# A change to a kernel

A Trainium2 kernel in raw Bass. Each change is traced through the code before it is run; then its result is given, and at the end why.

## The inputs

The reference program's inputs, by name, type and shape:

~~~text
x: float32 [4, 1024, 256]
ctx_768: float32 [4, 77, 192]
mask_BxS2_bk0: bool [4, 77]
L0_xattn_ln_x_g: float32 [192]
L0_xattn_ln_x_b: float32 [192]
L0_xattn_ln_l_g: float32 [256]
L0_xattn_ln_l_b: float32 [256]
L0_xattn_qn_g: float32 [64]
L0_xattn_kn_g: float32 [64]
L0_xattn_Wq: float32 [256, 256]
L0_xattn_Wkv: float32 [512, 192]
L0_xattn_Wlkv: float32 [512, 256]
L0_xattn_Wo: float32 [256, 256]
L0_xattn_bo: float32 [256]
L0_ffn_gate_w: float32 [64, 256]
L0_ffn_gate_bias: float32 [64]
L0_ffn_w_gate: float32 [64, 256, 128]
L0_ffn_w_up: float32 [64, 256, 128]
L0_ffn_w_down: float32 [64, 128, 256]
~~~

## The kernel

This version passes the check below. Parts that the changes do not touch are left out, as marked.

~~~python
from contextlib import ExitStack
import numpy as np
import concourse.bass as bass
from concourse import mybir
F32 = mybir.dt.float32
F32R = mybir.dt.float32r
BF16 = mybir.dt.bfloat16
U32 = mybir.dt.uint32
I32 = mybir.dt.int32
U8 = mybir.dt.uint8
ALU = mybir.AluOpType
ACT = mybir.ActivationFunctionType
AX = mybir.AxisListType
P = 128
B, S, D = 4, 1024, 256
NCTX, DCTX = 77, 192
H, DH = 4, 64
TPB = S // P
QT = 4
QW = QT * P
NKT = TPB + 1
NCP = NCTX + 1
NK = S + NCP
STEPS = [(0, 1), (2, 3), (4, 5), (6, 7), (8,)]
VW = DH + 1
E, TOPK, G, TG, CAP = 64, 8, 8, 4, 256
EG = E // G
I = 128
ROUTE_SCALE = 2.5
NTOK = B * S
DUMP = CAP
ROW = D + 1 + E
LN_EPS = 1e-5
RMS_EPS = 1e-8
BIG = 1e30
MAGIC = 0x5F3759DF
SIDE = 3
RING = 8
class Plan:
    def __init__(self, first, second, keys, route0, route1):
        self.tasks = []
        self.units = []
        self.steps = []
        self.blocks = []
        self.first, self.second, self.keys = first, second, keys
        self.route0, self.route1 = route0, route1
        key_tasks = self.key_tasks() if keys else []
        if first:
            self.maxes(1, 0)
            route = self.route_tasks(0)
            if keys:
                self.add("stats")
            for h in range(H):
                mine = self.mix(self.part(route, [0, 16, 24, 31, 31], h),
                                self.part(key_tasks, [0, 2, 12, 23, 28], h))
                if h == 0:
                    mine = [("idle",)] * 14 + mine
                if h + 1 < H:
                    self.block(1, h, self.mix(mine, self.max_tasks(1, h + 1)))
                else:
                    self.block(1, h, mine + (self.max_tasks(0, 0) if second else []))
        else:
            if keys:
                self.add("stats")
            for t in key_tasks:
                self.add(*t)
            if second:
                self.maxes(0, 0)
        route = self.route_tasks(1)
        if route1 == "project":
            route = [t for t in route if t[0] in ("proj", "store")]
        elif route1 == "rest":
            route = [t for t in route if t[0] not in ("proj", "store")]
        if not route1:
            route = []
        if second:
            for h in range(H):
                mine = self.part(route, [0, 14, 25, 31, 31], h)
                self.block(0, h, self.mix(mine, self.max_tasks(0, h + 1) if h + 1 < H else []))
        else:
            for t in route:
                self.add(*t)
    def part(self, tasks, cuts, h):
        n = len(tasks)
        return tasks[n * cuts[h] // cuts[-1]:n * cuts[h + 1] // cuts[-1]]
    def mix(self, a, b):
        out, i, j = [], 0, 0
        while i < len(a) or j < len(b):
            if j >= len(b) or (i < len(a) and i * len(b) <= j * len(a)):
                out.append(a[i])
                i += 1
            else:
                out.append(b[j])
                j += 1
        return out
    def add(self, kind, *args):
        if kind in ("ln_turn", "qk", "v", "q_turn", "k_turn", "max", "max_ctx", "qb", "proj", "hn_turn", "logits",
                    "pos"):
            self.units.append((kind, *args))
        if kind == "scores":
            self.steps.append(args)
            if args[2] == 0:
                self.blocks.append(args[:2])
        self.tasks.append((kind, *args))
    def key_tasks(self):
        out = [("z", 0), ("z", 1), ("ln_turn", 0)]
        behind = []
        for j in range(NKT):
            for t in (("qk", j), ("v", j), ("ln_turn", j + 1)):
                if t[0] == "ln_turn":
                    if j + 2 < NKT:
                        out.append(("z", j + 2))
                    if j + 1 == NKT:
                        continue
                out.append(t)
                for _ in range(2):
                    if behind:
                        out.append(behind.pop(0))
            if j % 2 == 1 or j == NKT - 1:
                pair = j // 2
                behind += [("rs", pair), ("norm", pair), ("hi", pair), ("lo", pair)]
                for k in range(2 * pair, j + 1):
                    if k < TPB:
                        behind.append(("q_turn", k))
                    behind.append(("k_turn", k))
        return out + behind + [("kv_done",)]
    def max_tasks(self, x, h):
        out = [("max", x, h, t, half) for t in range(QT) for half in range(2)]
        return out + [("max_ctx", x, h), ("neg", x, h), ("qb", x, h)]
    def maxes(self, x, h):
        for t in self.max_tasks(x, h):
            self.add(*t)
    def route_tasks(self, x):
        out = [("proj", x, t, h) for t in range(QT) for h in range(H)]
        out += [("store", x), ("hn_scale", x), ("hn", x, 0)]
        for t in range(QT):
            out.append(("hn_turn", x, t))
            if t + 1 < QT:
                out.append(("hn", x, t + 1))
            out.append(("logits", x, t))
        return out + [("gates", x), ("groups", x), ("best", x), ("pos", x), ("slots", x), ("weights", x),
                      ("scatter", x)]
    def block(self, x, h, side):
        side = list(side)
        n = len(STEPS)
        self.add("scores", x, h, 0)
        done = 0
        slots = 2 * n - 1
        at = 0
        for s in range(n):
            for kind in ("scores", "values"):
                if kind == "scores":
                    if s + 1 >= n:
                        continue
                    self.add("scores", x, h, s + 1)
                else:
                    self.add("values", x, h, s)
                at += 1
                upto = len(side) * at // slots
                for t in side[done:upto]:
                    self.add(*t)
                done = upto
        self.add("o_copy", x, h)
def build(nc, a, out):
    with ExitStack() as ctx:
        def sem(name):
            return ctx.enter_context(nc.semaphore(name))
        slot_rows = nc.dram_tensor("slot_rows", [E * CAP, ROW], F32).ap()
        odd_sum = nc.dram_tensor("odd_sum", [NTOK + DUMP, D], F32).ap()
        first_sem = sem("loaded")
        s = {"loaded": first_sem}
        names = ["const_made", "rows_free", "vec_step", "pool_step", "x_loaded", "xres_loaded", "xres_based", "ctx_loaded",
                 "mask_loaded", "mask_made", "stats_done", "z_made", "unit_full", "emptied_act", "emptied_vec",
                 "summed", "normed", "hi_made", "lo_made", "head_copied0", "head_copied1", "head_copied2", "head_copied3", "neg_made", "scores_full", "probs_made",
                 "values_done", "o_copied", "x2_stored", "hn_scaled", "hn_made", "sel_made", "slots_made",
                 "rows_made",
                 *[f"w_loaded{n}" for n in range(RING)], *[f"x_in{n}" for n in range(RING)],
                 "rows_turned", "turned_copied", "gate_up", "silu_made", "h_made", "y_full", "y_made", "add_done"]
        for n in names:
            s[n] = sem(n)
        last = s[names[-1]]
        scattered, added, filled = sem("scattered"), [sem("added_even"), sem("added_odd")], sem("filled")
        def fresh():
            nc.all_engine_barrier(sems_to_clear=range(first_sem.num, last.num + 1))
        with ExitStack() as p1:
            phase1(nc, a, out, slot_rows, odd_sum, s, scattered, filled, fresh, p1)
        with ExitStack() as p2:
            phase2(nc, a, out, slot_rows, odd_sum, s, added, fresh, p2)
def rsqrt(v, link, x, shifted, y, t):
    link(v.tensor_scalar(shifted, x.bitcast(U32), 1, None, ALU.logical_shift_right))
    link(v.tensor_scalar(y.bitcast(I32), shifted, -1.0, float(MAGIC), ALU.mult, ALU.add))
    for _ in range(3):
        link(v.scalar_tensor_tensor(t, y, -0.5, y, ALU.mult, ALU.mult))
        link(v.tensor_tensor(t, t, x, ALU.mult))
        link(v.scalar_tensor_tensor(y, t, 1.5, y, ALU.add, ALU.mult))
def phase1(nc, a, out, slot_rows, odd_sum, s, scattered, filled, fresh, ctx):
    def sb(name, shape, dt=F32):
        return ctx.enter_context(nc.sbuf_tensor(name, shape, dt))
# ... lines 199 to 209 left out
    tri = sb("tri", [P, P], BF16)
    ones = sb("ones_b", [P, P], BF16)
    one_row = sb("one_row", [1, P], F32R)
    slot_base = sb("slot_base", [P, E])
    group_no = sb("group_no", [P, G])
    token_id = sb("token_id", [P, TPB])
    K = sb("K", [P, H, NK], F32R)
    Kb = sb("Kb", [VW, H, NK], F32R)
    Kn = sb("Kn", [P, H, NK], F32R)
    V = sb("V", [P, H, NKT, VW])
    Vn = sb("Vn", [P, H, NKT, VW])
    Q = [sb("Q0", [P, H, QW], F32R), sb("Q1", [P, H, QW], F32R)]
    Q1n = sb("Q1n", [P, H, QW], F32R)
    QL = [sb("QL0", [P, H, QT, VW]), sb("QL1", [P, H, QT, VW])]
# ... lines 224 to 236 left out
    st_v, st_y, st_t, st_r = (sb(n, [P, NKT]) for n in ("st_v", "st_y", "st_t", "st_r"))
    st_i = sb("st_i", [P, NKT], U32)
    ln_s, ln_nb = sb("ln_s", [P, NKT]), sb("ln_nb", [P, NKT])
    z = sb("z", [P, 2, D])
    lnT = sb("lnT", [P, 2, 2, P])
    raw = sb("raw", [P, 4, 2 * H, DH])
    sq = sb("sq", [P, 2, 2 * H, DH])
    NR = 2 * 2 * H
    rs_v, rs_y, rs_t = (sb(n, [P, 2, NR]) for n in ("rs_v", "rs_y", "rs_t"))
    rs_i = sb("rs_i", [P, 2, NR], U32)
    st = sb("st", [P, 2, 2 * H, 2 * DH])
    mp = sb("mp", [P, QT, 3])
    mx = sb("mx", [P, QT])
    bnC, mvC = sb("bnC", [P, QT, 6]), sb("mvC", [P, QT, 2])
    c_v, c_y, c_t, c_nb = (sb(n, [P, QT]) for n in ("c_v", "c_y", "c_t", "c_nb"))
    c_i = sb("c_i", [P, QT], U32)
    rden = sb("rden", [P, 1])
    rows = [sb("rows0", [P, QT, ROW]), sb("rows1", [P, QT, ROW])]
    hnT = sb("hnT", [P, 2, 2, P])
    th = sb("th", [P, QT, E])
    sc, sfc, rep, sel, wsel, key = (sb(n, [P, QT, E]) for n in ("sc", "sfc", "rep", "sel", "wsel", "key"))
    g8 = sb("g8", [P, QT, G, 8])
    gs, gmask, pen = (sb(n, [P, QT, G]) for n in ("gs", "gmask", "pen"))
    gm8, v8, k8, adj = (sb(n, [P, QT, 8]) for n in ("gm8", "v8", "k8", "adj"))
    gi = sb("gi", [P, QT, 8], U32)
    gif = sb("gif", [P, QT, 8])
    geq = sb("geq", [P, QT, G, TG])
    selb = sb("selb", [P, QT, E], BF16)
    carry = sb("carry", [P, QT + 1, E], BF16)
    wden = sb("wden", [P, QT])
    not_full = sb("not_full", [P, 1], I32)
    slot_idx = [sb("slot_idx0", [P, QT, 8], U32), sb("slot_idx1", [P, QT, 8], U32)]
    ps_s = ctx.enter_context(nc.psum_tensor("ps_s", [P, 2, 2, QW], F32))
    ps_o = ctx.enter_context(nc.psum_tensor("ps_o", [P, QW], F32))
    ps_u = ctx.enter_context(nc.psum_tensor("ps_u", [P, SIDE, 512], F32))
    setup(nc, a, out, slot_rows, s, locals())
    main = locals()
    fresh()
    attend(nc, a, out, slot_rows, odd_sum, s, scattered, filled, main, Plan(False, True, True, False, False), -1)
    fresh()
    with nc.Fori(0, B - 1) as b:
        attend(nc, a, out, slot_rows, odd_sum, s, scattered, filled, main, Plan(True, True, True, True, True), b)
        fresh()
    attend(nc, a, out, slot_rows, odd_sum, s, scattered, filled, main, Plan(True, False, False, True, "project"), B - 1)
    fresh()
    not_full = count_full(nc, s, main)
    fresh()
    with nc.If(not_full > 0):
        attend(nc, a, out, slot_rows, odd_sum, s, scattered, filled, main, Plan(False, False, False, False, "rest"), B - 1)
        fresh()
def count_full(nc, s, m):
    counts, few = m["ps_u"][:, 0, 0:E], m["wden"]
    with nc.Block() as block:
        @block.tensor
        def _(pe):
            pe.matmul(counts, m["ones"][:], m["carry"][:, 0, :], start=True, stop=True).then_inc(s["unit_full"], 1)
        @block.vector
        def _(v):
            v.wait_ge(s["unit_full"], 1)
            v.tensor_scalar(m["key"][:, 0, :], counts, float(CAP), None, ALU.is_lt).then_inc(s["vec_step"], 1)
            v.wait_ge(s["vec_step"], 1)
            v.tensor_reduce(few[:, 0:1], m["key"][:, 0, :], AX.X, ALU.add).then_inc(s["vec_step"], 1)
            v.wait_ge(s["vec_step"], 2)
            v.tensor_copy(m["not_full"][:], few[:, 0:1])
    return nc.values_load(m["not_full"][0:1, 0:1], min_val=0, max_val=E)
def setup(nc, a, out, slot_rows, s, m):
    with ExitStack() as ctx:
        empty = m["rows"][0][:, 0:2, :]
        ctx.enter_context(nc.allow_non_contiguous_dma(reason="small constants"))
        with nc.Block() as block:
            LOADS = 11
            @block.sync
            def _(sp):
                for dst, src in ((m["wqkv"], a["wqkv"]), (m["wkvx"], a["wkvx"]), (m["gate"], a["gate"]),
                                 (m["ln_g"], a["ln_g"]), (m["ln_b"], a["ln_b"]), (m["lx_g"], a["lx_g"]),
                                 (m["lx_b"], a["lx_b"])):
                    sp.dma_start(dst[:], src).then_inc(s["loaded"], 16)
                sp.dma_start(m["gate_bias"][:], a["gate_bias"].to_broadcast([P, E])).then_inc(s["loaded"], 16)
                sp.dma_start(m["bo"][:], a["bo"].to_broadcast([P, D])).then_inc(s["loaded"], 16)
                sp.dma_start(m["qk_g"][:], a["qk_g"].to_broadcast([P, 2 * DH])).then_inc(s["loaded"], 16)
                sp.wait_ge(s["const_made"], 2)
                sp.dma_start(m["wo"][0:DH, :, 0:D], a["wo"]).then_inc(s["loaded"], 16)
                sp.wait_ge(s["loaded"], 16 * LOADS)
            @block.gpsimd
            def _(pool):
                n = 0
                def link(ins):
                    nonlocal n
                    n += 1
                    ins.then_inc(s["pool_step"], 1)
                    pool.wait_ge(s["pool_step"], n)
                link(pool.memset(m["wo"][:], 0.0))
                pool.memset(m["wo"][DH:VW, :, D:D + 1], 1.0).then_inc(s["const_made"], 2)
                pool.wait_ge(s["const_made"], 2)
                link(pool.memset(empty, 0.0))
                link(pool.iota(empty[:, :, D:D + 1], pattern=[[P, 2], [0, 1]], base=NTOK, channel_multiplier=1,
                               allow_small_or_imprecise_dtypes=True))
                link(pool.memset(m["ident"][:], 0.0))
                link(pool.affine_select(out=m["ident"][:], in_=m["ident"][:], compare_op=ALU.not_equal, fill=1.0,
                                        base=0, pattern=[[-1, P]], channel_multiplier=1))
                link(pool.memset(m["ones"][:], 1.0))
                link(pool.affine_select(out=m["tri"][:], in_=m["ones"][:], compare_op=ALU.is_gt, fill=0.0,
                                        base=0, pattern=[[1, P]], channel_multiplier=-1))
                link(pool.iota(m["slot_base"][:], pattern=[[CAP, E]], base=1, channel_multiplier=0,
                               allow_small_or_imprecise_dtypes=True))
                link(pool.iota(m["group_no"][:], pattern=[[1, G]], base=0, channel_multiplier=0,
                               allow_small_or_imprecise_dtypes=True))
                link(pool.iota(m["token_id"][:], pattern=[[P, TPB]], base=0, channel_multiplier=1,
                               allow_small_or_imprecise_dtypes=True))
            @block.vector
            def _(v):
                v.memset(m["one_row"][:].bitcast(F32), 1.0)
                v.memset(m["Kb"][DH:VW, :, :].bitcast(F32), 1.0)
                v.memset(m["V"][:], 1.0)
                v.memset(m["Vn"][:], 1.0)
                v.memset(m["mv"][:], 1.0)
                v.memset(m["raw"][:], 1.0)
                v.memset(m["sq"][:], 1.0)
                v.memset(m["carry"][:], 0.0)
                v.memset(m["QL1n"][:], 0.0)
                v.memset(m["rows"][1][:], 0.0)
                v.memset(m["slot_idx"][1][:], 1 << 20)
                v.memset(m["Kn"][:].bitcast(F32), 0.0)
                v.memset(m["K"][:, :, NK - 1:NK].bitcast(F32), 0.0)
                v.memset(m["mask_row"][:].bitcast(F32), -BIG)
                v.wait_ge(s["loaded"], 16 * LOADS)
                for h in range(H):
                    v.scalar_tensor_tensor(m["gam"][:, h, :], m["qk_g"][:, 0:DH], DH ** -0.5,
                                           m["qk_g"][:, DH:2 * DH], ALU.mult, ALU.mult)
def attend(nc, a, out, slot_rows, odd_sum, s, scattered, filled, m, plan, b):
    K, Kb, Kn, V, Vn, Q, Q1n, QL, QL1n = (m[n] for n in ("K", "Kb", "Kn", "V", "Vn", "Q", "Q1n", "QL", "QL1n"))
    ps_s, ps_o, ps_u, probs, oT, qbT = (m[n] for n in ("ps_s", "ps_o", "ps_u", "probs", "oT", "qbT"))
    ident, lnT, z, st, raw, sq = (m[n] for n in ("ident", "lnT", "z", "st", "raw", "sq"))
    xin, xres, rows, hnT = (m[n] for n in ("xin", "xres", "rows", "hnT"))
    QUAD_SCATTERS = 16 * QT * TOPK
    def unit_owner(u):
        return "vec" if u[0] in ("max", "max_ctx", "proj", "pos") else "act"
# ... lines 374 to 380 left out
    def bank(u):
        return ps_u[:, unit_no[u] % SIDE, :]
    def wait_full(eng, u):
        eng.wait_ge(s["unit_full"], unit_no[u] + 1)
    def count_empty(u):
        return sum(unit_owner(w) == unit_owner(u) for w in units[:unit_no[u] + 1])
    def wait_empty(eng, u):
        eng.wait_ge(s["emptied_" + unit_owner(u)], count_empty(u))
    def rows_of(j):
        return P if j < TPB else NCTX
    def q_place(j):
        return (Q[0], QL[0], j) if j < QT else (Q1n, QL1n, j - QT)
    x_dram = a["x"].rearrange("(b t p) d -> b p t d", b=B, p=P)
    out_dram = out[0:NTOK, :].rearrange("(b t p) d -> b p t d", b=B, p=P)
    def of_batch(ap, n):
        return ap[n] if isinstance(n, int) else ap[bass.ds(n, 1)][0]
    with nc.Block() as block:
        @block.sync
        def _(sp):
            if plan.keys:
                sp.dma_start(xin[:], of_batch(x_dram, b + 1)).then_inc(s["x_loaded"], 16)
                sp.dma_start(m["xctx"][:], of_batch(a["ctx"], b + 1)).then_inc(s["ctx_loaded"], 16)
            n_mask = 0
            for use, i, n in ((plan.first, 0, b), (plan.second, 1, b + 1)):
                if use:
                    n_mask += 2
                    sp.dma_start(m["mask_u8"][:, i:i + 1], of_batch(a["mask_col"], n)).then_inc(s["mask_loaded"], 16)
                    sp.dma_start(m["mask_row8"][:, i, :], of_batch(a["mask_row"], n)).then_inc(s["mask_loaded"], 16)
            def load_residual(x):
                sp.dma_start(xres[:], of_batch(x_dram, b)[:, QT * x:QT * x + QT, :]).then_inc(s["xres_loaded"], 16)
            if plan.route0:
                load_residual(0)
            if plan.keys and not plan.first:
                zero = rows[1][:, 0:2, 0:D]
                sp.dma_start(slot_rows.rearrange("(e p t) r -> p e (t r)", p=P, t=2),
                             rows[0][:, 0:2, :].rearrange("p t r -> p (t r)").unsqueeze(1).to_broadcast(
                                 [P, E, 2 * ROW])).then_inc(filled, 16)
                sp.dma_start(out[NTOK:NTOK + DUMP, :].rearrange("(p t) d -> p t d", t=2), zero).then_inc(filled, 16)
                sp.dma_start(odd_sum.rearrange("(p t) d -> p t d", p=P),
                             rows[1][:, 0:1, 0:D].to_broadcast([P, (NTOK + DUMP) // P, D])).then_inc(filled, 16)
            def copy_head(h):
                for dst, src in ((K[:, h, :], Kn[:, h, :]), (Kb[0:DH, h, :], Kn[0:DH, h, :]),
                                 (V[:, h, :, :], Vn[:, h, :, :]), (Q[1][:, h, :], Q1n[:, h, :]),
                                 (QL[1][:, h, :, :], QL1n[:, h, :, :])):
                    sp.dma_start(dst.bitcast(F32), src.bitcast(F32)).then_inc(s[f"head_copied{h}"], 16)
            def keys_made():
                wait_empty(sp, ("k_turn", NKT - 1))
                sp.wait_ge(s["lo_made"], (NKT + 1) // 2)
            stored = 0
            for t in plan.tasks:
                if t[0] == "kv_done":
                    keys_made()
                    if not plan.first:
                        for h in range(H):
                            copy_head(h)
                if t[0] == "o_copy" and t[1] == 1 and plan.second:
                    if t[2] == 0:
                        keys_made()
                    sp.wait_ge(s["values_done"], len(STEPS) * (block_no[t[1:]] + 1))
                    copy_head(t[2])
                if t[0] == "store":
                    stored += 1
                    x = t[1]
                    wait_empty(sp, ("proj", x, QT - 1, H - 1))
                    sp.dma_start(of_batch(out_dram, b)[:, QT * x:QT * x + QT, :], xres[:]).then_inc(s["x2_stored"], 16)
                if t == ("logits", 0, QT - 1):
                    sp.wait_ge(s["x2_stored"], 16)
                    sp.wait_ge(s["hn_made"], QT)
                    load_residual(1)
            if stored:
                sp.wait_ge(s["x2_stored"], 16 * stored)
            if plan.keys and not plan.first:
                sp.wait_ge(filled, 16 * 3)
        @block.gpsimd
        def _(pool):
            n = 0
            def add_bias(x):
                pool.wait_ge(s["xres_loaded"], 16 * (x + 1))
                for j in range(QT):
                    pool.tensor_tensor(xres[:, j, :], xres[:, j, :], m["bo"][:], ALU.add).then_inc(s["xres_based"], 1)
                    pool.wait_ge(s["xres_based"], QT * x + j + 1)
            def scatter(x):
                for q in range(QT):
                    for k in range(TOPK):
                        pool.indirect_dma_start(
                            out=slot_rows, out_offset=bass.IndirectOffsetOnAxis(
                                ap=m["slot_idx"][x][:, q, k:k + 1], axis=0),
                            in_=rows[x][:, q, :], in_offset=None, bounds_check=E * CAP - 1,
                            oob_is_err=False).then_inc(scattered, 16)
            if plan.route0:
                add_bias(0)
                scatter(1)
                pool.wait_ge(scattered, b * (2 * QUAD_SCATTERS) + QUAD_SCATTERS)
                pool.sem_inc(s["rows_free"], 1)
            for t in plan.tasks:
                if t[0] == "scatter" and (t[1] == 0 or not plan.second):
                    n += 1
                    pool.wait_ge(s["slots_made"], n)
                    pool.wait_ge(s["rows_made"], n)
                    pool.wait_ge(s["hn_made"], QT * n)
                    scatter(t[1])
                if t == ("logits", 0, QT - 1):
                    add_bias(1)
        @block.tensor
        def _(pe):
            def free_bank(u):
                if unit_no[u] >= SIDE:
                    wait_empty(pe, units[unit_no[u] - SIDE])
            for t in plan.tasks:
# ... lines 490 to 492 left out
                if kind == "ln_turn":
# ... lines 494 to 496 left out
                    for c in range(2):
                        i = pe.transpose(bank(t)[0:w, c * P:c * P + rj], z[0:rj, j % 2, c * w:(c + 1) * w],
                                         ident[0:rj, 0:rj])
                    i.then_inc(s["unit_full"], 1)
                elif kind in ("qk", "v"):
                    j = t[1]
                    rj = rows_of(j)
                    wait_empty(pe, ("ln_turn", j))
                    w = P if j < TPB else DCTX // 2
                    if kind == "qk":
# ... lines 507 to 509 left out
                    for c in range(2):
# ... lines 511 to 514 left out
                        i = pe.matmul(dst, lnT[0:w, j % 2, c, 0:rj], rhs, start=(c == 0), stop=(c == 1))
                    i.then_inc(s["unit_full"], 1)
                elif kind in ("q_turn", "k_turn"):
                    j = t[1]
# ... lines 519 to 523 left out
                    for h in range(H):
                        i = pe.transpose(bank(t)[:, h * P:h * P + rj], st[0:rj, j % 2, h0 + h, :], ident[0:rj, 0:rj])
                    i.then_inc(s["unit_full"], 1)
                elif kind in ("max", "max_ctx", "qb"):
                    x, h = t[1:3]
                    keys = K if x == 1 else Kn
                    if x == 0:
                        wait_empty(pe, ("k_turn", NKT - 1))
                    if kind == "max":
                        tile, half = t[3:5]
                        i = pe.matmul(bank(t)[:, :], Q[x][:, h, tile * P:(tile + 1) * P],
                                      keys[:, h, half * 512:(half + 1) * 512], start=True, stop=True)
                    elif kind == "max_ctx":
                        pe.wait_ge(s["mask_made"], 4 if plan.first and plan.second else 2)
                        pe.matmul(bank(t)[:, 0:QT * NCP], m["one_row"][:],
                                  m["mask_row"][:, 1 - x, :, :].rearrange("o q k -> o (q k)"), start=True, stop=False,
                                  skip_group_check=True)
                        for tile in range(QT):
                            i = pe.matmul(bank(t)[:, tile * NCP:(tile + 1) * NCP],
                                          Q[x][:, h, tile * P:(tile + 1) * P], keys[:, h, S:NK],
                                          start=False, stop=(tile == QT - 1), skip_group_check=True)
                    else:
                        pe.wait_ge(s["neg_made"], max_no[(x, h)] + 1)
                        for tile in range(QT):
                            i = pe.transpose(bank(t)[0:VW, tile * P:(tile + 1) * P], QL[x][:, h, tile, :], ident[:])
                    i.then_inc(s["unit_full"], 1)
                elif kind == "scores":
                    x, h, st_ = t[1:]
                    n = step_no[t[1:]]
                    wait_empty(pe, ("qb", x, h))
                    if x == 0:
                        pe.wait_ge(s[f"head_copied{h}"], 16 * 5)
                    if n >= 2:
                        pe.wait_ge(s["probs_made"], n - 1)
                    for i_kt, kt in enumerate(STEPS[st_]):
                        rk = rows_of(kt)
                        dst = ps_s[0:rk, n % 2, i_kt, :]
                        pe.matmul(dst, K[:, h, kt * P:kt * P + rk], Q[x][:, h, :], start=True, stop=False)
                        i = pe.matmul(dst, Kb[:, h, kt * P:kt * P + rk], qbT[max_no[(x, h)] % 2][:],
                                      start=False, stop=True)
                    i.then_inc(s["scores_full"], 1)
                elif kind == "values":
                    x, h, st_ = t[1:]
                    n = step_no[t[1:]]
                    pe.wait_ge(s["probs_made"], n + 1)
                    if st_ == 0 and block_no[(x, h)] >= 1:
                        pe.wait_ge(s["o_copied"], block_no[(x, h)])
                    for i_kt, kt in enumerate(STEPS[st_]):
                        rk = rows_of(kt)
                        i = pe.matmul(ps_o[0:VW, :], V[0:rk, h, kt, :], probs[0:rk, n % 2, i_kt, :],
                                      start=(kt == 0), stop=(kt == NKT - 1))
                    i.then_inc(s["values_done"], 1)
                elif kind == "proj":
                    x, tile, h = t[1:]
                    if x == 1:
                        pe.wait_ge(s["o_copied"], H)
                    i = pe.matmul(bank(t)[:, 0:D + 1], oT[x][:, h, tile * P:(tile + 1) * P], m["wo"][:, h, :],
                                  start=True, stop=True)
                    i.then_inc(s["unit_full"], 1)
                elif kind == "hn_turn":
                    x, tile = t[1:]
                    n = [u for u in units if u[0] == "hn_turn"].index(t)
                    pe.wait_ge(s["hn_made"], n + 1)
                    for c in range(2):
                        i = pe.transpose(bank(t)[:, c * P:(c + 1) * P], rows[x][:, tile, c * P:(c + 1) * P], ident[:])
                    i.then_inc(s["unit_full"], 1)
                elif kind == "logits":
                    n = logit_units.index(t)
                    wait_empty(pe, ("hn_turn",) + t[1:])
                    for c in range(2):
                        i = pe.matmul(bank(t)[:, 0:E], hnT[:, n % 2, c, :], m["gate"][:, c, :],
                                      start=(c == 0), stop=(c == 1))
                    i.then_inc(s["unit_full"], 1)
                elif kind == "pos":
                    n = [u for u in units if u[0] == "pos"].index(t)
                    pe.wait_ge(s["sel_made"], n + 1)
                    for tile in range(QT):
                        dst = bank(t)[:, tile * E:(tile + 1) * E]
                        pe.matmul(dst, m["tri"][:], m["selb"][:, tile, :], start=(tile == 0), stop=False,
                                  skip_group_check=True)
                        i = pe.matmul(dst, m["ones"][:], m["carry"][:, tile, :], start=False, stop=(tile == QT - 1),
                                      skip_group_check=True)
                    i.then_inc(s["unit_full"], 1)
        @block.scalar
        def _(act):
            for t in plan.tasks:
                kind = t[0]
                if kind in ("ln_turn", "qk", "v", "q_turn", "k_turn", "qb", "hn_turn", "logits"):
                    wait_full(act, t)
                if kind == "z":
# ... lines 614 to 616 left out
                    if j >= 2:
                        wait_full(act, ("ln_turn", j - 2))
                    src = xin[:, j, :] if j < TPB else m["xctx"][:]
                    act.activation(z[0:rj, j % 2, 0:w], src, ACT.Identity, scale=m["ln_s"][0:rj, j:j + 1],
                                   bias=m["ln_nb"][0:rj, j:j + 1]).then_inc(s["z_made"], 1)
                elif kind == "ln_turn":
                    j = t[1]
                    rj = rows_of(j)
# ... lines 625 to 648 left out
                elif kind == "hi":
# ... lines 650 to 652 left out
                    if pair >= 1:
                        wait_full(act, ("k_turn", 2 * pair - 1))
                    a0 = 2 * (pair % 2)
                    act.activation(st[:, 0:n, :, 0:DH].bitcast(F32R), raw[:, a0:a0 + n, :, :], ACT.Copy)
# ... lines 657 to 670 left out
                elif kind == "qb":
                    x, h = t[1:]
                    n = max_no[(x, h)]
                    if n >= 2:
                        act.wait_ge(s["scores_full"], step_no[blocks[n - 2] + (len(STEPS) - 1,)] + 1)
                    act.activation(qbT[n % 2][:], bank(t)[0:VW, :], ACT.Copy).then_inc(s["emptied_act"], 1)
                elif kind == "scores":
# ... lines 678 to 685 left out
                    else:
                        act.wait_ge(s["mask_made"], 4 if plan.first and plan.second else 2)
                        act.activation(probs[0:NCTX, n % 2, 0, :], ps_s[0:NCTX, n % 2, 0, :], ACT.Exp,
                                       bias=m["mask_bias"][:, 1 - x:2 - x]).then_inc(s["probs_made"], 1)
                elif kind == "o_copy":
                    x, h = t[1:]
                    n = block_no[(x, h)]
                    act.wait_ge(s["values_done"], len(STEPS) * (n + 1))
                    act.activation(oT[x][:, h, :], ps_o[0:VW, :], ACT.Copy).then_inc(s["o_copied"], 1)
                elif kind == "hn":
                    x, tile = t[1:]
# ... lines 697 to 717 left out
        def _(v):
            n_vec = 0
            def link(ins):
                nonlocal n_vec
                n_vec += 1
                ins.then_inc(s["vec_step"], 1)
                v.wait_ge(s["vec_step"], n_vec)
            made = 0
            for use, i in ((plan.first, 0), (plan.second, 1)):
                if use:
                    v.wait_ge(s["mask_loaded"], 64 if plan.first and plan.second else 32)
                    v.tensor_scalar(m["mask_bias"][:, i:i + 1], m["mask_u8"][:, i:i + 1], BIG, -BIG, ALU.mult,
                                    ALU.add).then_inc(s["mask_made"], 1)
# ... lines 731 to 734 left out
            for t in plan.tasks:
# ... lines 736 to 759 left out
                elif kind == "v":
                    j = t[1]
                    wait_empty(v, ("qk", j))
                    at = 2 * H * (j % 2)
                    v.tensor_reduce(m["rs_v"][:, j // 2 % 2, at:at + 2 * H], sq[:, j % 2, :, :], AX.X, ALU.add
# ... lines 765 to 794 left out
                elif kind == "max_ctx":
                    v.tensor_reduce(m["mp"][:, :, 2:3], bank(t)[:, 0:QT * NCP].rearrange("p (q k) -> p q k", q=QT),
                                    AX.X, ALU.max).then_inc(s["emptied_vec"], 1)
                elif kind == "neg":
                    x, h = t[1:]
                    wait_empty(v, ("max_ctx", x, h))
                    link(v.tensor_reduce(m["mx"][:], m["mp"][:], AX.X, ALU.max))
                    v.tensor_scalar(QL[x][:, h, :, DH:VW], m["mx"][:].unsqueeze(2), -1.0, None, ALU.mult
# ... lines 803 to 821 left out
                elif kind == "gates":
# ... lines 823 to 825 left out
                    if x == 1 and plan.route0:
                        v.wait_ge(s["rows_free"], 1)
                    wait_empty(v, ("logits", x, QT - 1))
                    link(v.tensor_scalar(sc[:], th[:], 1.0, 0.5, ALU.add, ALU.mult))
                    link(v.tensor_tensor(sfc[:], sc[:], m["gate_bias"][:].unsqueeze(1).to_broadcast([P, QT, E]),
# ... lines 831 to 864 left out
                        link(v.tensor_tensor(m["carry"][:, q + 1, :], m["carry"][:, q, :], m["selb"][:, q, :],
                                             ALU.add))
                    v.tensor_tensor(m["carry"][:, QT, :], m["carry"][:, QT - 1, :], m["selb"][:, QT - 1, :], ALU.add
                                    ).then_inc(s["sel_made"], 1)
# ... lines 869 to 871 left out
                    link(v.tensor_reduce(m["wden"][:], m["wsel"][:], AX.X, ALU.add))
                    link(v.tensor_scalar(m["wden"][:], m["wden"][:], 1e-20, None, ALU.add))
# ... lines 874 to 890 left out
                elif kind == "slots":
                    x = t[1]
                    key = m["key"]
                    wait_empty(v, ("pos", x))
                    v.wait_ge(s["sel_made"], n_quad)
                    link(v.tensor_copy(m["carry"][:, 0, :], m["carry"][:, QT, :]))
# ... lines 897 to 903 left out
def phase2(nc, a, out, slot_rows, odd_sum, s, added, fresh, ctx):
    def sb(name, shape, dt=F32):
        return ctx.enter_context(nc.sbuf_tensor(name, shape, dt))
    START = RING
# ... lines 908 to 915 left out
    ps_x = ctx.enter_context(nc.psum_tensor("ps_x", [P, 2, 2, CAP], F32))
    ps_g = ctx.enter_context(nc.psum_tensor("ps_g", [P, 2, 2, CAP], F32))
    ps_y = ctx.enter_context(nc.psum_tensor("ps_y", [P, 2, 2, D], F32))
    rows_dram = slot_rows.rearrange("(e p t) r -> e p t r", p=P, t=2)
    PASSES = E // RING - 1
    def steps(eng, first, step):
        with eng.Fori(0, PASSES) as it:
            for r in range(RING):
                step(first + r, it)
        for c in range(first + RING * PASSES, E):
            step(c, 0)
    def at(c, it, n=0, k=1):
        return k * (c + n) + (it * (k * RING) if not isinstance(it, int) else 0)
    with nc.Block() as block:
        @block.sync
        def _(sp):
            def load(c, it):
                r = c % RING
                e = at(c, it)
                sp.dma_start(w[:, r, :], a["wexp"][e] if isinstance(e, int) else a["wexp"][bass.ds(e, 1)][0]
                             ).then_inc(s[f"w_loaded{r}"], 16)
                sp.dma_start(xr[:, r, :, :], rows_dram[e] if isinstance(e, int) else rows_dram[bass.ds(e, 1)][0]
                             ).then_inc(s[f"x_in{r}"], 16)
            def reload(c, it):
                sp.wait_ge(s["y_full"], at(c, it, 1 - RING + START))
                sp.wait_ge(s["y_made"], at(c, it, 1 - RING + START))
                load(c, it)
            for c in range(RING):
                load(c, 0)
            steps(sp, RING, reload)
        @block.tensor
        def _(pe):
            def turn(c, it):
                pe.wait_ge(s[f"x_in{c % RING}"], 16 * (c // RING + 1) + (it * 16 if not isinstance(it, int) else 0))
                pe.wait_ge(s["turned_copied"], at(c, it, START - 1))
                for k in range(2):
                    for t in range(2):
                        i = pe.transpose(ps_x[:, c % 2, k, t * P:(t + 1) * P],
                                         xr[:, c % RING, t, k * P:(k + 1) * P], ident[:])
                i.then_inc(s["rows_turned"], 1)
            def gate_up(c, it):
                pe.wait_ge(s[f"w_loaded{c % RING}"], 16 * (c // RING + 1) + (it * 16 if not isinstance(it, int) else 0))
                pe.wait_ge(s["turned_copied"], at(c, it, START + 1))
                pe.wait_ge(s["h_made"], at(c, it, START - 1))
                for part in range(2):
                    for k in range(2):
                        o = (2 * part + k) * I
                        i = pe.matmul(ps_g[:, c % 2, part, :], w[:, c % RING, o:o + I], xT[:, c % 2, k, :],
                                      start=(k == 0), stop=(k == 1))
                i.then_inc(s["gate_up"], 1)
            def down(c, it):
                pe.wait_ge(s["h_made"], at(c, it, START + 1))
                pe.wait_ge(s["y_made"], at(c, it, START - 1))
                for t in range(2):
                    i = pe.matmul(ps_y[:, c % 2, t, :], hid[:, c % 2, t * P:(t + 1) * P],
                                  w[:, c % RING, 4 * I:4 * I + D], start=True, stop=True)
                i.then_inc(s["y_full"], 1)
            pe.sem_inc(s["gate_up"], START)
            pe.sem_inc(s["y_full"], START)
            pe.wait_ge(s["const_made"], 1)
            turn(0, 0)
            turn(1, 0)
            gate_up(0, 0)
            def step(c, it):
                if c < E - 1:
                    turn(c + 1, it)
                gate_up(c, it)
                down(c - 1, it)
            steps(pe, 1, step)
            down(E - 1, 0)
        @block.scalar
        def _(act):
            def copy(c, it):
                act.wait_ge(s["rows_turned"], at(c, it, 1))
                act.wait_ge(s["gate_up"], at(c, it, START - 1))
                act.activation(xT[:, c % 2, :, :], ps_x[:, c % 2, :, :], ACT.Copy).then_inc(s["turned_copied"], 1)
            def gate(c, it):
                act.wait_ge(s["gate_up"], at(c, it, START + 1))
                act.wait_ge(s["h_made"], at(c, it, START - 1))
                act.activation(silu[:, c % 2, :], ps_g[:, c % 2, 0, :], ACT.Silu).then_inc(s["silu_made"], 1)
            act.sem_inc(s["turned_copied"], START)
            copy(0, 0)
            copy(1, 0)
            gate(0, 0)
            def step(c, it):
                if c < E - 1:
                    copy(c + 1, it)
                gate(c, it)
            steps(act, 1, step)
        @block.vector
        def _(v):
            def hidden(c, it):
                v.wait_ge(s["silu_made"], at(c, it, 1))
                v.wait_ge(s["y_full"], at(c, it, START - 1))
                v.tensor_tensor(hid[:, c % 2, :], silu[:, c % 2, :], ps_g[:, c % 2, 1, :], ALU.mult
                                ).then_inc(s["h_made"], 1)
            def weigh(c, it):
                r = c % RING
                v.wait_ge(s["y_full"], at(c, it, START + 1))
                v.wait_ge(s["add_done"], at(c, it, START - RING + 1))
                for t in range(2):
                    col = at(c, it, D + 1)
                    v.tensor_scalar(y[:, r, t, :], ps_y[:, c % 2, t, :],
                                    xr[:, r, t, col:col + 1] if isinstance(col, int) else xr[:, r, t, bass.ds(col, 1)],
                                    None, ALU.mult)
                v.tensor_copy(ids[:, r, :].unsqueeze(2), xr[:, r, :, D:D + 1]).then_inc(s["y_made"], 1)
            v.sem_inc(s["h_made"], START)
            v.sem_inc(s["y_made"], START)
            hidden(0, 0)
            def step(c, it):
                hidden(c, it)
                weigh(c - 1, it)
            steps(v, 1, step)
            weigh(E - 1, 0)
        @block.gpsimd
        def _(pool):
            def add(c, it):
                r = c % RING
                for t in range(2):
                    pool.indirect_dma_start(
                        out=(out, odd_sum)[c % 2], out_offset=bass.IndirectOffsetOnAxis(ap=ids[:, r, t:t + 1], axis=0),
                        in_=y[:, r, t, :], in_offset=None, bounds_check=NTOK + DUMP - 1, oob_is_err=True,
                        compute_op=ALU.add).then_inc(added[c % 2], 16)
            def step(c, it):
                pool.wait_ge(s["y_made"], at(c, it, START + 1))
                pool.wait_ge(added[c % 2], 32 * (c // 2) + (it * (16 * RING) if not isinstance(it, int) else 0))
                pool.sem_inc(s["add_done"], 1)
                add(c, it)
            pool.memset(ident[:], 0.0).then_inc(s["pool_step"], 1)
            pool.wait_ge(s["pool_step"], 1)
            pool.affine_select(out=ident[:], in_=ident[:], compare_op=ALU.not_equal, fill=1.0,
                               base=0, pattern=[[-1, P]], channel_multiplier=1).then_inc(s["const_made"], 1)
            pool.sem_inc(s["add_done"], START)
            for c in range(2):
                pool.wait_ge(s["y_made"], at(c, 0, START + 1))
                add(c, 0)
            steps(pool, 2, step)
            for parity in range(2):
                pool.wait_ge(added[parity], 16 * E)
    fresh()
    join(nc, out, odd_sum, s, ctx)
def join(nc, out, odd_sum, s, ctx):
    PARTS, BUFS, T = 8, 4, NTOK // P // 8
    even = ctx.enter_context(nc.sbuf_tensor("even_rows", [P, BUFS, T, D], F32))
    odd = ctx.enter_context(nc.sbuf_tensor("odd_rows", [P, BUFS, T, D], F32))
# ... lines 1061 to 1064 left out
        def _(sp):
            for n in range(PARTS):
                if n >= BUFS:
                    sp.wait_ge(s[f"w_loaded{n % BUFS}"], 16 * (n // BUFS))
                sp.dma_start(even[:, n % BUFS, :, :], out_v[n]).then_inc(s[f"x_in{n % BUFS}"], 16)
                sp.dma_start(odd[:, n % BUFS, :, :], odd_v[n]).then_inc(s[f"x_in{n % BUFS}"], 16)
        @block.vector
        def _(v):
            for n in range(PARTS):
                v.wait_ge(s[f"x_in{n % BUFS}"], 32 * (n // BUFS + 1))
                v.tensor_tensor(even[:, n % BUFS, :, :], even[:, n % BUFS, :, :], odd[:, n % BUFS, :, :], ALU.add
                                ).then_inc(s["y_made"], 1)
        @block.scalar
        def _(act):
            for n in range(PARTS):
                act.wait_ge(s["y_made"], n + 1)
                act.dma_start(out_v[n], even[:, n % BUFS, :, :]).then_inc(s[f"w_loaded{n % BUFS}"], 16)
            for n in range(BUFS):
                act.wait_ge(s[f"w_loaded{n}"], 16 * (PARTS // BUFS))
def kernel(x, ctx_768, mask_BxS2_bk0, L0_xattn_ln_x_g, L0_xattn_ln_x_b, L0_xattn_ln_l_g, L0_xattn_ln_l_b,
# ... lines 1085 to 1088 left out
    def chunks(wt, rows):
        return wt.reshape(-1, rows, wt.shape[-1]).transpose(1, 0, 2)
# ... lines 1091 to 1114 left out
    for name, value in data.items():
        arrays[f"in_{name}"] = np.ascontiguousarray(value)
        aps[name] = nc.dram_tensor(f"in_{name}", value.shape, mybir.dt.from_np(value.dtype),
                                   kind="ExternalInput").ap()
    out = nc.dram_tensor("out_rows", (NTOK + DUMP, D), F32, kind="ExternalOutput").ap()
# ... lines 1120 to 1123 left out
~~~

## The check

Each version is built for the chip and then run in the instruction-level simulator with its race detector on. The run must end, and the outputs must be finite and agree with the reference within bounds. A version can fail by a data race, a semaphore race, a deadlock, NaN or inf, wrong values, a read of memory that it has not written, or a refusal by the build. The simulator fills memory that was never written with NaN and refuses most reads of bytes that still belong to an earlier tile.

## Change 1, to the kernel above

~~~diff
--- before.py
+++ after.py
@@ -36,6 +36,11 @@
 MAGIC = 0x5F3759DF
 SIDE = 3
 RING = 8
+COST = {"idle": 8.0, "z": 0.3, "ln_turn": 0.8, "qk": 1.4, "v": 0.9, "rs": 2.6, "norm": 1.8, "hi": 2.0, "lo": 2.2,
+        "q_turn": 0.7, "k_turn": 0.7, "kv_done": 0.0, "max": 0.7, "max_ctx": 0.9, "neg": 0.5, "qb": 0.6,
+        "proj": 1.0, "store": 0.0, "hn_scale": 2.6, "hn": 0.4, "hn_turn": 0.6, "logits": 0.6, "gates": 3.8,
+        "groups": 3.2, "best": 3.5, "pos": 0.8, "slots": 2.0, "weights": 2.5, "scatter": 0.0}
+IDLE = 8.0
 class Plan:
     def __init__(self, first, second, keys, route0, route1):
         self.tasks = []
@@ -45,51 +50,68 @@
         self.first, self.second, self.keys = first, second, keys
         self.route0, self.route1 = route0, route1
         key_tasks = self.key_tasks() if keys else []
+        route = self.route_tasks(1) if route1 else []
         if first:
             self.maxes(1, 0)
-            route = self.route_tasks(0)
             if keys:
                 self.add("stats")
+            pinned = [self.max_tasks(1, h) for h in range(1, H)] + [self.max_tasks(0, 0) if second else []]
+            if second:
+                sides = self.spread(self.mix(self.route_tasks(0), key_tasks), pinned, IDLE)
+            else:
+                sides = self.last_sides(route)
+                route = sides.pop()
             for h in range(H):
-                mine = self.mix(self.part(route, [0, 16, 24, 31, 31], h),
-                                self.part(key_tasks, [0, 2, 12, 23, 28], h))
-                if h == 0:
-                    mine = [("idle",)] * 14 + mine
-                if h + 1 < H:
-                    self.block(1, h, self.mix(mine, self.max_tasks(1, h + 1)))
+                if h == H - 1 and second:
+                    self.block(1, h, sides[h] + pinned[h])
                 else:
-                    self.block(1, h, mine + (self.max_tasks(0, 0) if second else []))
+                    self.block(1, h, self.mix(sides[h], pinned[h]))
         else:
-            if keys:
-                self.add("stats")
             for t in key_tasks:
                 self.add(*t)
             if second:
                 self.maxes(0, 0)
-        route = self.route_tasks(1)
-        if route1 == "project":
-            route = [t for t in route if t[0] in ("proj", "store")]
-        elif route1 == "rest":
-            route = [t for t in route if t[0] not in ("proj", "store")]
-        if not route1:
-            route = []
         if second:
+            pinned = [self.max_tasks(0, h) for h in range(1, H)] + [[]]
+            sides = self.spread(route, pinned, 0.0)
             for h in range(H):
-                mine = self.part(route, [0, 14, 25, 31, 31], h)
-                self.block(0, h, self.mix(mine, self.max_tasks(0, h + 1) if h + 1 < H else []))
+                self.block(0, h, self.mix(sides[h], pinned[h]))
         else:
             for t in route:
                 self.add(*t)
-    def part(self, tasks, cuts, h):
-        n = len(tasks)
-        return tasks[n * cuts[h] // cuts[-1]:n * cuts[h + 1] // cuts[-1]]
+    def last_sides(self, route1):
+        route0 = self.route_tasks(0)
+        proj = [[t for t in route1 if t[0] == "proj" and t[3] == h] for h in range(H)]
+        cut = [i for i, t in enumerate(route0) if t[0] == "hn_scale"][0]
+        cut2 = route0.index(("logits", 0, QT - 1)) + 1
+        rest = route0[cut2:]
+        n = len(rest) // 2
+        return [route0[:cut], route0[cut:cut2], self.mix(proj[0] + proj[1], rest[:n]), self.mix(proj[2], rest[n:]),
+                proj[3] + [t for t in route1 if t[0] != "proj"]]
+    def cost(self, tasks):
+        return sum(COST[t[0]] for t in tasks)
+    def spread(self, tasks, pinned, first_idle):
+        share = (self.cost(tasks) + sum(self.cost(p) for p in pinned) + first_idle) / len(pinned)
+        out, i = [], 0
+        for n, p in enumerate(pinned):
+            room = share - self.cost(p) - (first_idle if n == 0 else 0.0)
+            mine = [("idle", first_idle)] if n == 0 and first_idle else []
+            while i < len(tasks) and (room > 0 or n == len(pinned) - 1):
+                room -= self.cost(tasks[i:i + 1])
+                mine.append(tasks[i])
+                i += 1
+            out.append(mine)
+        return out
     def mix(self, a, b):
-        out, i, j = [], 0, 0
+        out, i, j, done_a, done_b = [], 0, 0, 0.0, 0.0
+        all_a, all_b = max(self.cost(a), 0.1), max(self.cost(b), 0.1)
         while i < len(a) or j < len(b):
-            if j >= len(b) or (i < len(a) and i * len(b) <= j * len(a)):
+            if j >= len(b) or (i < len(a) and done_a / all_a <= done_b / all_b):
+                done_a += self.cost(a[i:i + 1])
                 out.append(a[i])
                 i += 1
             else:
+                done_b += self.cost(b[j:j + 1])
                 out.append(b[j])
                 j += 1
         return out
@@ -144,9 +166,9 @@
         side = list(side)
         n = len(STEPS)
         self.add("scores", x, h, 0)
-        done = 0
         slots = 2 * n - 1
         at = 0
+        whole, done = self.cost(side), 0.0
         for s in range(n):
             for kind in ("scores", "values"):
                 if kind == "scores":
@@ -156,10 +178,9 @@
                 else:
                     self.add("values", x, h, s)
                 at += 1
-                upto = len(side) * at // slots
-                for t in side[done:upto]:
-                    self.add(*t)
-                done = upto
+                while side and (at == slots or done < whole * at / slots):
+                    done += self.cost(side[:1])
+                    self.add(*side.pop(0))
         self.add("o_copy", x, h)
 def build(nc, a, out):
     with ExitStack() as ctx:
@@ -264,7 +285,6 @@
     selb = sb("selb", [P, QT, E], BF16)
     carry = sb("carry", [P, QT + 1, E], BF16)
     wden = sb("wden", [P, QT])
-    not_full = sb("not_full", [P, 1], I32)
     slot_idx = [sb("slot_idx0", [P, QT, 8], U32), sb("slot_idx1", [P, QT, 8], U32)]
     ps_s = ctx.enter_context(nc.psum_tensor("ps_s", [P, 2, 2, QW], F32))
     ps_o = ctx.enter_context(nc.psum_tensor("ps_o", [P, QW], F32))
@@ -277,28 +297,8 @@
     with nc.Fori(0, B - 1) as b:
         attend(nc, a, out, slot_rows, odd_sum, s, scattered, filled, main, Plan(True, True, True, True, True), b)
         fresh()
-    attend(nc, a, out, slot_rows, odd_sum, s, scattered, filled, main, Plan(True, False, False, True, "project"), B - 1)
+    attend(nc, a, out, slot_rows, odd_sum, s, scattered, filled, main, Plan(True, False, False, True, True), B - 1)
     fresh()
-    not_full = count_full(nc, s, main)
-    fresh()
-    with nc.If(not_full > 0):
-        attend(nc, a, out, slot_rows, odd_sum, s, scattered, filled, main, Plan(False, False, False, False, "rest"), B - 1)
-        fresh()
-def count_full(nc, s, m):
-    counts, few = m["ps_u"][:, 0, 0:E], m["wden"]
-    with nc.Block() as block:
-        @block.tensor
-        def _(pe):
-            pe.matmul(counts, m["ones"][:], m["carry"][:, 0, :], start=True, stop=True).then_inc(s["unit_full"], 1)
-        @block.vector
-        def _(v):
-            v.wait_ge(s["unit_full"], 1)
-            v.tensor_scalar(m["key"][:, 0, :], counts, float(CAP), None, ALU.is_lt).then_inc(s["vec_step"], 1)
-            v.wait_ge(s["vec_step"], 1)
-            v.tensor_reduce(few[:, 0:1], m["key"][:, 0, :], AX.X, ALU.add).then_inc(s["vec_step"], 1)
-            v.wait_ge(s["vec_step"], 2)
-            v.tensor_copy(m["not_full"][:], few[:, 0:1])
-    return nc.values_load(m["not_full"][0:1, 0:1], min_val=0, max_val=E)
 def setup(nc, a, out, slot_rows, s, m):
     with ExitStack() as ctx:
         empty = m["rows"][0][:, 0:2, :]
@@ -576,7 +576,7 @@
                 elif kind == "proj":
                     x, tile, h = t[1:]
                     if x == 1:
-                        pe.wait_ge(s["o_copied"], H)
+                        pe.wait_ge(s["o_copied"], h + 1)
                     i = pe.matmul(bank(t)[:, 0:D + 1], oT[x][:, h, tile * P:(tile + 1) * P], m["wo"][:, h, :],
                                   start=True, stop=True)
                     i.then_inc(s["unit_full"], 1)
~~~

### Trace

1. The diff, hunk by hunk.
- Constants: adds `COST` (kinds to floats) and `IDLE`.
- `Plan.__init__`: `route` becomes `route_tasks(1)` when `route1` is set. With `first`, sides come from `spread`/`mix`, or from `last_sides`. In the `else` branch, `if keys: self.add("stats")` is deleted. `part` goes; `last_sides`, `cost` and `spread` arrive.
- `mix` and `block`: weigh by cost instead of by count.
- `phase1`: `not_full` (4 bytes a partition) is dropped; the last `attend` takes `route1=True`; `count_full` and the `nc.If` go.
- PE `proj`: the `o_copied` wait for x=1 goes from `H` to `h + 1`.

2. `COST` and the kinds. Kinds passed to `cost` come from key tasks (`z, ln_turn, qk, v, rs, norm, hi, lo, q_turn, k_turn, kv_done`), max tasks (`max, max_ctx, neg, qb`), route tasks (`proj` through `scatter`), and `idle`. Each has an entry. `stats` has none, but it only goes through `self.add`, so no KeyError arises.

3. `block` and `mix`. Does `block` lose a task? The loop reaches `at == slots`: for n=5, `slots` is 9, and the visits number 4 scores plus 5 values, so 9. At 9 the condition `at == slots` drains `side`. `mix` keeps the order inside each list and empties both. `spread` empties `tasks` at `n == len(pinned) - 1`. No task is lost here. With an empty route, as in the first plan, `mix([], pinned)` returns pinned, and `block` on an empty side adds no side task.

4. `proj` with `h + 1`. Is `o_copied` at `h + 1` proof of `oT[1][:, h, :]`? The increments come from `act.activation(oT[x][:, h, :], ...).then_inc(s["o_copied"], 1)` in block order. With `first`, blocks (1,0)..(1,3) come first, so count 1 means h=0, 2 means h=1, and 4 means h=3. In the last plan `proj[0]+proj[1]` sits in block 2, after `o_copy` of blocks 0 and 1; `proj[2]` sits in block 3; `proj[3]` comes after all blocks. PE therefore never waits on an `o_copy` whose own matmuls stand later in its queue. That wait is sound.

5. Does the last plan overwrite `xres` early? `load_residual(1)` is issued at `("logits", 0, QT-1)`, the end of `sides[1]`, after `x2_stored` 16 and `hn_made` QT. `proj` of x=1 begins in `sides[2]`. Which wait the vector side takes in `proj` is left out. `store` for x=1 waits on `("proj", 1, QT-1, H-1)`, the last of `proj[3]`, so it still follows every projection.

6. Removed blocks. `count_full` carried its own `unit_full` and `vec_step` waits inside a separate `Block` with its own clears; nothing later uses `not_full`. The "rest" tasks now run inside the last `attend`, and `scatter` for x=1 fires there because `not plan.second`. Its waits `slots_made`, `rows_made` and `hn_made` at n=2 and 2*QT match two routes in one plan.

7. The loop plan, Plan(True, True, True, True, True). `maxes(1,0)` is followed by `if keys: self.add("stats")`, which stays. Key tasks spread over blocks 0 to 3, ahead of `pinned[3]`, the max tasks of (0,0). SP's `keys_made()` at `o_copy` (1,0) waits on the last `k_turn`. Could something behind it on SP be needed for that? Behind it lie possibly the x=0 store and `load_residual(1)`; the printed key tasks read `xin` and `xctx`, loaded at the top. No cycle shows in the printed lines.

8. The first plan, Plan(False, True, True, False, False). `first` is False, so the `else` branch runs. It now holds only `for t in key_tasks: self.add(*t)` and `maxes(0, 0)`. Does `key_tasks` supply `stats`? It starts `out = [("z", 0), ("z", 1), ("ln_turn", 0)]` and adds `qk, v, ln_turn, z, rs, norm, hi, lo, q_turn, k_turn, kv_done`; no `stats`. The diff does not alter it. The first plan's task list therefore contains no `stats`, where before it opened with one.

9. Who needs it? ScalarE runs `z` with `scale=m["ln_s"][0:rj, j:j + 1]` and `bias=m["ln_nb"]...`, and reads `xin`. Setup, as printed, never writes `ln_s` or `ln_nb`. The semaphore list has `stats_done`, and no printed line increments it or waits on it; the vector lines 736-759 and the ScalarE lines 614-616 are left out.
- Could the statistics be computed outside the task loop? The lines between the mask setup and `for t in plan.tasks` are four, and `mask_made` must reach 2 per use while one increment is printed, so the second mask write (`mask_row`) must stand there. The Plan's explicit `stats` entry is what places the work, since the loop plan puts it after `maxes(1, 0)`.
- So in the first `attend` nothing on VectorE fills `ln_s` and `ln_nb` or raises `stats_done`.

10. What the first symptom is. The printed `z` code has no wait on `x_loaded` or `ctx_loaded`, though it reads `xin`; the ordering must come from an unseen wait just ahead, and `stats_done` is the name fitting it. Semaphores were cleared by `fresh()` just before, so it stands at 0. ScalarE then blocks at `("z", 0)`. PE's `ln_turn` 0 needs `z_made`, which stays at 0; VectorE's `v` waits on `wait_empty(v, ("qk", 0))`, an `emptied_act` count ScalarE never gives; SP, after its loads, blocks in `keys_made()`. All four engines stand still. If the unseen lines held no such wait, `z` would instead read never-written `ln_s`, a NaN or unwritten read.

11. Weighing. Spreading, last sides and the `o_copied` change close. The missing `stats` in the first `attend` is certain on every schedule and is met first, before any loop pass. The forecast is a hang at `z` 0, with an unwritten read as the weaker alternative resting on the unseen lines.

Verdict before the run: it deadlocks (chance of passing: 4 in 100).

### Result

The version deadlocked.

~~~text
DeadlockException: Deadlock detected!
simulate(): machine quiescent with 44 timeline(s) still parked — deadlock:
  core 0 I-1001: parked on SemWait { wait: SyncWait { sync_type: semaphore, id: 114, ant_name: Some("emptied_act"), wait_mode: sem_ge_imm, wait_value: Some(2), wait_reg: None }, receive_overhead_ns: 7 }
  core 0 I-1278: parked on SemWait { wait: SyncWait { sync_type: semaphore, id: 96, ant_name: Some("barrier_Pool_Activation_PE_DVE_SP_gather"), wait_mode: sem_ge_imm, wait_value: Some(4), wait_reg: None }, receive_overhead_ns: 8 }
  core 0 I-149: parked on SemWait { wait: SyncWait { sync_type: semaphore, id: 114, ant_name: Some("emptied_act"), wait_mode: sem_ge_imm, wait_value: Some(44), wait_reg: None }, receive_overhead_ns: 0 }
[cut]
~~~

## Trying a fix

Steps 8 and 9 found it. The wait for `emptied_act` at 2 fits VectorE at `("v", 0)`, behind `ln_turn` 0 and `qk` 0. The 44 counts 9+9+9+8+9 key units, as in `keys_made()`. The first plan needs its deleted `stats` entry back, ahead of `key_tasks`.

~~~diff
--- before.py
+++ after.py
@@ -68,4 +68,6 @@
                     self.block(1, h, self.mix(sides[h], pinned[h]))
         else:
+            if keys:
+                self.add("stats")
             for t in key_tasks:
                 self.add(*t)
~~~

With `stats` ahead of the key tasks, the first plan has the same task order as before the change, so `z` 0 can run. No unit, step or block count and no space total moves. The risk is a fault this hang hid: the loop plan's new spread, or the last plan, where `proj` of x=1 now comes head by head and its VectorE lines are left out. The printed waits follow plan order in both, so a pass is likely. Chance of passing: 86 in 100.

The patched version passed the check.

The pass confirms that the missing entry caused the hang, and shows no second fault; the patched version was not run on a chip. It cures the fault, adds no further order and gives up only the deletion. "the same task order as before the change" is false: it holds through `maxes(0, 0)`, but `block` now places side tasks by cost. That `z` 0 waits for `stats` rests on left-out lines.

## Why change 1 failed

The rule comes from the code: a wait on a semaphore that `fresh()` clears needs the increments it counts to come after that clear and before the next one. For an increment made by a plan's task, that means a task of the same plan. Before the change, the `else` branch of `Plan.__init__` added `stats` ahead of the key tasks, and that protected the first `attend`. A chip would hang too; the Trainium skill's page on debugging hangs lists unsatisfiable semaphore waits as a cause.

The trace in hindsight. The forecast before the run was right. Steps 8 and 9 decided it, and both hold. Step 10 foresaw VectorE stopped at `("qk", 0)` and SP in `keys_made()`, which the message's counts fit. It rested on left-out lines for the wait ahead of `z` and for PE's wait on `z_made`, and step 9 tied `stats` to `stats_done` by the name. The deadlock settles step 10's alternative: no unwritten read was reported first. The patched version keeps the changes that steps 3 to 7 closed, and it passed the check.

To carry over. When a task-list builder is rewritten, list the tasks of each plan it is called with, and check that a task deleted from one branch is still added for every plan whose consumers wait on it.
